# A change to a kernel

A Trainium2 kernel in raw Bass. Each change is traced through the code before it is run; then its result is given, and at the end why.

## The inputs

From the reference program:

~~~python
kernel_name = 'mk_prb_d1_jaxref_r8_616b84'
~~~

The reference program's inputs, by name, type and shape:

~~~text
L0_attn_x: float32 [4, 512, 128]
L0_attn_w_qkv: float32 [384, 128]
L0_attn_w_proj: float32 [128, 128]
L0_attn_b_proj: float32 [128]
L0_attn_rel_bias_table: float32 [32, 16]
L0_ffn_q_nw: float32 [255, 128]
L0_ffn_q_nb: float32 [255]
L0_ffn_q_w1: float32 [256, 128, 16]
L0_ffn_q_b1: float32 [256, 16]
L0_ffn_q_w2: float32 [256, 16, 128]
L0_ffn_q_b2: float32 [256, 128]
L0_ffn_k_nw: float32 [255, 128]
L0_ffn_k_nb: float32 [255]
L0_ffn_k_w1: float32 [256, 128, 16]
L0_ffn_k_b1: float32 [256, 16]
L0_ffn_k_w2: float32 [256, 16, 128]
L0_ffn_k_b2: float32 [256, 128]
L0_ffn_v_nw: float32 [255, 128]
L0_ffn_v_nb: float32 [255]
L0_ffn_v_w1: float32 [256, 128, 16]
L0_ffn_v_b1: float32 [256, 16]
L0_ffn_v_w2: float32 [256, 16, 128]
L0_ffn_v_b2: float32 [256, 128]
L0_ffn_f_nw: float32 [255, 128]
L0_ffn_f_nb: float32 [255]
L0_ffn_f_w1: float32 [256, 128, 16]
L0_ffn_f_b1: float32 [256, 16]
L0_ffn_f_w2: float32 [256, 16, 128]
L0_ffn_f_b2: float32 [256, 128]
~~~

## The kernel

This version passes the check below. Parts that the changes do not touch are left out, as marked.

~~~python
from contextlib import ExitStack
import concourse.bass as bass
from concourse import mybir
F32 = mybir.dt.float32
F32R = mybir.dt.float32r
BF16 = mybir.dt.bfloat16
I32 = mybir.dt.int32
ALU = mybir.AluOpType
ACT = mybir.ActivationFunctionType
X = mybir.AxisListType.X
P = 128
NB, NS = 4, 512
KT = NS // P
NT = NB * KT
H, D = 16, 8
HG = 4
HR = P // HG
NG = H // HG
BUCKETS = 32
SAT = 92
WIN = P + 2 * SAT
STRIP = 2 * NS - P
LEAVES, LW, NODES = 256, 16, 256
LB = P // LW
BLK = LEAVES // LB
TILES = NT + BLK
GT = 4
LOGIT_BANKS = ((2, 3), (4, 5))
PATH_BANKS = (6, 7)
CELL = LEAVES // 8 + 1
CHUNKS = 4
GROUPS = TILES // GT
NTREE = 3
TF = 3
ROW = P + 1
WROW = 2 * P + 1
U = HG * KT
LAG = 4
SLOTS = U + LAG
EARLY = 2
WEIGH_AT = 6
EPS_LN, EPS_SD = 1e-5, 1e-5
LOWEST = -3.0e38
C_ID, C_LQ, C_LK, C_HEAD, C_ONE, C_LEAF, C_B8, C_T, C_REV, C_N = 0, 128, 129, 130, 134, 138, 139, 171, 172, 300
CREDIT = {"ks": 1, "km": 1, "max": 2, "acc": 1, "osb": 1, "pv": 8, "p2": 17, "ot": 1, "pr": 1, "at": 1, "ex": 2,
          "yl": 1, "hr": 1, "hh": 1, "hm": 1, "mk": 1, "yy": 1, "st": 16}
STEPS = NB * NG
STAGE_AT = {"x": 0, "h": 2, "m": 3, "y": 5}
EVERY = 4
TREES_FROM, QK_FROM, ATT_FROM, ROUTE_FROM, F_FROM = -16, 131, 139, 174, 226
ATT_PE, ATT_DVE, ATT_ACT = {"s": 0, "p": 2, "o": 3}, {"s": 0, "o": 3}, {"s": 1, "p": 2}
def slot_of(n, at):
    return n * SLOTS + at
def stages(slot_):
    found = []
    for what, d in STAGE_AT.items():
        for first, start, count in ((0, TREES_FROM, NTREE * GROUPS), (NTREE * GROUPS, F_FROM, GROUPS)):
            k, rest = divmod(slot_ - start - d, EVERY)
            if rest == 0 and 0 <= k < count:
                found.append((what, first + k))
    return found
def qk_at(slot_):
    t = slot_ - QK_FROM
    return [t] if 0 <= t < 2 * NB else []
def attend(delays, slot_):
    return [(k, i) for i in range(NT) for k, d in reversed(delays.items()) if ATT_FROM + 2 * i + d == slot_]
def window(kt):
    return max(0, P * kt - SAT), min(NS, P * kt + P + SAT)
def backward(a):
    (step, n), (one, cols) = a.ap
    return bass.AP(tensor=a.tensor, offset=a.offset + one * (cols - 1), ap=[[step, n], [-one, cols]])
def build(nc, x, wq, wk, wv, wp, bp, table, onehot, cf, cb, nw, nb, wl, b2, out):
    bias_hi = nc.dram_tensor("bias_hi", [H, 2 * NS], F32).ap()
    bias_lo = nc.dram_tensor("bias_lo", [H, 2 * NS], F32).ap()
    bias_bf = nc.dram_tensor("bias_bf", [H, 2 * NS], BF16).ap()
    xs = [nc.dram_tensor(f"xs{t}", [TILES * P, ROW], F32).ap() for t in range(2)]
    ys = [nc.dram_tensor(f"ys{t}", [TILES * P, P], F32).ap() for t in range(NTREE)]
    ctx = ExitStack()
    with ctx:
        def sb(name, shape, dt=F32):
            return ctx.enter_context(nc.sbuf_tensor(name, shape, dt))
        xnT = sb("xnT", [P, NB * NS])
# ... lines 83 to 85 left out
        qs = sb("qs", [P, 2, NS], F32R)
        km = sb("km", [P, 2, HG, NS], F32R)
        ks = sb("ks", [P, NS])
        pt = sb("pt", [P, 2, HG, NS])
        osb = sb("osb", [P, NS])
        v_all = sb("v_all", [P, NT, P])
# ... lines 92 to 99 left out
        wq_s = sb("wq_s", [P, NG, P])
        wk_s = sb("wk_s", [P, NG, P])
# ... lines 102 to 109 left out
        lkc = sb("lkc", [P, 1])
        fc = sb("fc", [P, 2, H])
        fb = sb("fb", [P, 3, H], BF16)
        kl = sb("kl", [P, NG, P], BF16)
        kr = sb("kr", [P, NS], BF16)
        hmask = sb("hmask", [P, HG])
# ... lines 116 to 131 left out
        sm = sb("sm", [P, 5, BLK])
        flat = lambda a: a.rearrange("p a b -> p (a b)")
        t1, t2, t3 = flat(pt[:, 0]), flat(pt[:, 1]), flat(yt[:, 0])
        xn2T = flat(yt[:, 1])
        nodes = flat(v_all[:])
        path_bf = b_pT[:].bitcast(BF16)
        paths = path_bf[:, 0:2 * LEAVES].rearrange("p (h l) -> p h l", h=2)
        blks = path_bf[:, 2 * LEAVES:2 * LEAVES + 2 * (BLK + 2)].rearrange("p (h l) -> p h l", h=2)
        bitsT = flat(yt[:, 2]).bitcast(BF16).rearrange("p (h t) -> p h t", h=2)
        leafT = flat(yt[:, 0]).bitcast(BF16).rearrange("p (h t) -> p h t", h=2)
        nw_f, nb_f = flat(xTs[:])[:, 0:NODES], flat(xTs[:])[:, NODES:2 * NODES]
        yT, bits_f, work_f = flat(yt[:, 0]), flat(yt[:, 1]), flat(yt[:, 2])
        tok = lambda a: a.rearrange("p (t c) -> p t c", c=P)
        f_hi = km[0:H, 0, 0:2].rearrange("p a b -> p (a b)")
        f_lo = km[0:H, 0, 2:4].rearrange("p a b -> p (a b)")
        f_bf = attT[0:H, :].bitcast(BF16)
        bpb = att[:, 0, :]
        tab_s = osb[0:BUCKETS, 0:H]
        nb_rows = osb[0:2 * (NTREE + 1), P:2 * P]
        qT = [flat(t[:]) for t in (xTs, hr, hm, yl)]
        kT = wt[:].rearrange("p a b c -> p (a b c)")
        b_ex = [xl[:].rearrange("p a b c -> p (a b c)")[:, i * NS:(i + 1) * NS] for i in range(2)]
        ps = ctx.enter_context(nc.psum_tensor("ps", [P, 8, NS], F32))
        OB, WB = 4, 6
        BB = {"x": 5, "h": 5, "m": 7, "y": 7}
        FB = (BB["x"], BB["m"])
        VB = (2, 3, 4, 5)
        XB = (4, 5, 0, 1)
        PJ = (1, 0)
        bank = lambda i: ps[:, i, :]
        S = {n: ctx.enter_context(nc.semaphore(n)) for n in (
            "d_ew0 d_ew1 d_ew2 d_ew3 d_x d_c d_w d_u d_b d_f d_z d_n d_sc tc pa oh hb pop nbt d_nb z_mx pl tab_in d_far aug lkc mxc "
            "sl tick rt_in rt_out ones ln_m ln_r ln_sub ln_sq ln_out xT_ps xT_sb xnT_sb tab_ps tab_sb v_ps v_sb lg bit oh5 rk rt id wsc "
            "proj p1 mt p2 pv ot at pr h ex osb ats vr qs ks km max qs2 rc norm acc "
            "lx0 lx1 lw0 lw1 st xT xTs hh hr mk hm yy yl d_nf yT_ps yT_sb "
            "g_y g_v0 g_v1 g_v2 g_v3 g_b g_o0 g_o1 g_o2 g_o3 t_ps t_sb s_ps s_mx s_ex pT_ps pT_sb o_ps y_sb y_add dv d_out").split()}
        LX, LW_ = (S["lx0"], S["lx1"]), (S["lw0"], S["lw1"])
        block = ctx.enter_context(nc.Block())
        @block.sync
        def _(sp):
            for n, k in CREDIT.items():
                sp.sem_inc(S[n], k)
# ... lines 174 to 176 left out
            for i, t in enumerate((xTs, hr)):
                sp.dma_start(flat(t[0:BUCKETS]), onehot[:, i * NS:(i + 1) * NS]).then_inc(S["d_f"], 16)
            sp.dma_start(tab_s, table).then_inc(S["d_f"], 16)
            sp.dma_start(nb_rows, bass.AP(tensor=nb.tensor, offset=0, ap=[[P, 2 * (NTREE + 1)], [1, P]])).then_inc(S["d_nb"], 16)
            for i, bucket in enumerate((BUCKETS // 2 - 1, BUCKETS - 1)):
                sp.dma_start(far[:, i, :], bass.AP(tensor=table.tensor, offset=bucket * H, ap=[[0, P], [1, H]])
                             ).then_inc(S["d_far"], 16)
            sp.dma_start(bpb, bass.AP(tensor=bp.tensor, offset=0, ap=[[0, P], [1, P]])).then_inc(S["d_w"], 16)
            for dst, src in ((wv_s, wv), (wp_s, wp), (wq_s, wq), (wk_s, wk)):
                sp.dma_start(dst[:], src).then_inc(S["d_w"], 16)
            sp.dma_start(nodes[:, 0:NTREE * NODES].rearrange("p (a n) -> p a n", n=NODES), nw[:, 0:NTREE, :]).then_inc(S["d_n"], 16)
            sp.wait_ge(S["z_mx"], 1)
            n = 3
            zeros = flat(mx[:])[:, 0:n * ROW].unsqueeze(1).to_broadcast([P, TILES // n, n * ROW])
            for t in range(2):
                sp.dma_start(xs[t].rearrange("(p a r) c -> p a (r c)", p=P, r=n),
                             zeros).then_inc(S["d_z"], 16)
            sp.wait_ge(S["tab_sb"], 3)
            sp.dma_start(bias_hi, f_hi.bitcast(F32)).then_inc(S["d_b"], 16)
            sp.dma_start(bias_lo, f_lo.bitcast(F32)).then_inc(S["d_b"], 16)
            sp.dma_start(bias_bf, f_bf).then_inc(S["d_b"], 16)
            sp.wait_ge(S["d_b"], 48)
            for dst, tab in ((u_hi, bias_hi), (u_lo, bias_lo)):
                sp.dma_start(dst[:].bitcast(F32), bass.AP(tensor=tab.tensor, offset=NS - P - SAT,
# ... lines 201 to 203 left out
            def rows(n):
                t, m = divmod(n, GROUPS)
                sp.dma_start(xl[:, n % 2], xs[t % 2][m * GT * P:(m + 1) * GT * P, :].rearrange("(t p) c -> p t c", p=P)
                             ).then_inc(LX[n % 2], 16)
            def blocks(n):
                return [sp.value_load(ew[0:1, n * GT + k:n * GT + k + 1], min_val=0, max_val=4 * BLK - 1) for k in range(GT)]
            def weights(block_of, par):
                for k, e in enumerate(block_of):
                    sp.dma_start(wt[:, par, k, :], wl[bass.ds(e, 1), :, :].rearrange("a p c -> p (a c)")).then_inc(LW_[par], 16)
# ... lines 213 to 255 left out
        def _(pool):
            pool.memset(flat(mx[:]), 0.0).then_inc(S["z_mx"], 1)
            pool.memset(xr[:, :, P:ROW], 0.0).then_inc(S["ones"], 1)
            pool.memset(v_aug[:].rearrange("p a b c d -> p (a b c d)"), 1.0).then_inc(S["ones"], 1)
            done = [0]
            def settle(ins):
                done[0] += 1
                ins.then_inc(S["pl"], 1)
                pool.wait_ge(S["pl"], done[0])
            G = nc.gpsimd
            def far_rows():
# ... lines 267 to 282 left out
                settle(G.tensor_tensor(lkc[:], lkc[:], rowm[:, 29:30], ALU.subtract))
                G.tensor_tensor(lkc[:], lkc[:], rowm[:, 30:31], ALU.subtract).then_inc(S["lkc"], 1)
                settle(G.memset(hmask[:], 0.0))
                for j in range(HG):
# ... lines 287 to 295 left out
                pool.sem_inc(S["aug"], 1)
# ... lines 297 to 325 left out
            def left_rows():
                settle(G.memset(left[:].rearrange("p a b -> p (a b)"), -1.0))
                settle(G.affine_select(left[:], left[:], [[-P, KT], [P, KT - 1]], ALU.is_ge, 0.0,
                                       base=P - SAT - 1, channel_multiplier=-1))
                pool.wait_ge(S["d_z"], 32)
                for k in range(2 * HG):
                    c = HR * (k // 2) + 25 + 3 * (k % 2)
                    G.tensor_copy(mx[:, :, c:c + 3], left[:]).then_inc(S["mxc"], 1)
            def scatter(t):
                pool.wait_ge(S["sl"], t + 1)
                if t >= 2:
                    pool.wait_ge(S["mk"], GROUPS * (t - 1) + CREDIT["mk"])
                settle(G.tensor_copy(xr[:, :, P], part_of[:, t, :]))
                for k in range(NT):
                    pool.indirect_dma_start(out=xs[t % 2][:, :], out_offset=bass.IndirectOffsetOnAxis(ap=slot[:, t, k:k + 1], axis=0),
                                            in_=xr[:, k, :], in_offset=None).then_inc(S["d_sc"], 16)
                pool.wait_ge(S["d_sc"], 16 * NT * (t + 1))
            def fetch(dst, src, idx, op, done):
                pool.indirect_dma_start(out=dst, out_offset=None, in_=src[:, :],
                                        in_offset=bass.IndirectOffsetOnAxis(ap=idx, axis=0), compute_op=op).then_inc(done, 16)
            def gather_b2(t):
                for k in range(NT):
                    fetch(yt[:, t, k, :], b2, leaf[:, t, k:k + 1], ALU.bypass, S["g_b"])
            def gather(t):
                pool.wait_ge(S["g_b"], 16 * NT * (t + 1))
                pool.wait_ge(S["st"], 16 * GROUPS * (t + 1) + CREDIT["st"])
                for k in range(NT):
                    fetch(yt[:, t, k, :], ys[t], slot[:, t, k:k + 1], ALU.add, S["g_y"] if t < 2 else S[f"g_v{k // KT}"])
                if t < 2:
                    pool.wait_ge(S["g_y"], 16 * NT * (t + 1))
# ... lines 356 to 360 left out
            far_rows()
            pool.wait_ge(S["d_w"], 16 * 5)
            pool.wait_ge(S["ln_sub"], 1)
            pool.wait_ge(S["ln_sq"], 1)
            nc.gpsimd.tensor_tensor(acc[:], acc[:], bpb.unsqueeze(1).to_broadcast([P, NT, P]), ALU.add).then_inc(S["wsc"], 1)
            left_rows()
            scatter(0)
# ... lines 368 to 389 left out
        def _(dve):
            V = nc.vector
            count = [0]
            def then(ins):
                count[0] += 1
                ins.then_inc(S["dv"], 1)
                dve.wait_ge(S["dv"], count[0])
            col = lambda c, n=1: cst[:, c:c + n]
            lg_bank = lambda k: bank(k).rearrange("p (t n) -> p t n", n=NODES)
            HT = NT // 2
            rev = ps[0:H, WB:WB + 2, :]
            two = lambda a: a.rearrange("p (a b) -> p a b", a=2)
            def table_high():
                dve.wait_ge(S["tab_ps"], 1)
                V.tensor_copy(two(f_hi), rev).then_inc(S["tab_sb"], 1)
            def table_low():
                dve.wait_ge(S["tab_sb"], 1)
                V.tensor_tensor(two(f_lo), rev, two(f_hi).bitcast(F32), ALU.subtract).then_inc(S["tab_sb"], 1)
                V.tensor_copy(two(f_bf), rev).then_inc(S["tab_sb"], 1)
            def inverse_root(k, nth):
                v, r, e = st[:, k, :], st[:, 6, :], st[:, 7, :]
                dve.wait_ge(S["rt_in"], nth)
                dve.wait_ge(S["rt_out"], nth)
                then(V.reciprocal(r, st[:, 5, :]))
                then(V.tensor_tensor(e, r, r, ALU.mult))
                then(V.tensor_tensor(e, e, v, ALU.mult))
                then(V.tensor_scalar(e, e, -0.5, 1.5, ALU.mult, ALU.add))
                then(V.tensor_tensor(v, r, e, ALU.mult))
# ... lines 418 to 458 left out
            for k in range(4):
                dve.wait_ge(S["xT_ps"], k + 1)
                V.tensor_copy(xnT[:, k * NS:(k + 1) * NS], bank(k)).then_inc(S["xnT_sb"], 1)
            table_low()
            dve.wait_ge(S["d_w"], 16 * 5)
            dve.wait_ge(S["d_c"], 32)
            V.tensor_copy(rev_r[:], col(C_REV, P)).then_inc(S["wsc"], 1)
            V.tensor_scalar(wq_s[:], wq_s[:], float(D) ** -0.5, None, ALU.mult).then_inc(S["wsc"], 1)
            dve.wait_ge(S["ones"], 2)
            def decide(t, nbv, bits, work, where):
# ... lines 469 to 509 left out
            def ranked(t, work, rank):
                here = work.bitcast(BF16)[:, 30 * NT:62 * NT].rearrange("p (t n) -> p t n", n=BLK)
                dve.wait_ge(S["rk"], t + 1)
                c = lambda i, n=BLK: sm[:, i, 0:n]
                then(V.tensor_scalar(whole[:], ps[:, rank[1], 0:BLK], float(P - 1), None, ALU.add))
                then(V.tensor_scalar(whole[:], whole[:], -P, None, ALU.bitwise_and))
                then(V.tensor_copy(c(0), whole[:]))
                yield
                V.memset(c(2), 1.0)
                then(V.memset(c(3), 0.0))
                then(V.tensor_tensor_scan(c(3), c(2), c(0), 0.0, ALU.mult, ALU.add))
                then(V.tensor_tensor(c(1), c(3), c(0), ALU.subtract))
                rows = work[:, 32 * NT:64 * NT].rearrange("p (t n) -> p t n", n=BLK)
                V.tensor_tensor(rows, bank(rank[0]).rearrange("p (t n) -> p t n", n=BLK),
                                c(1).unsqueeze(1).to_broadcast([P, NT, BLK]), ALU.add).then_inc(S["rt"], 1)
                dve.wait_ge(S["rt"], t + 1)
                yield
                then(V.tensor_tensor(rows, rows, here, ALU.mult))
                then(V.tensor_reduce(st[:, 5, :], rows, X, ALU.add))
                V.tensor_copy(slot[:, t, :], st[:, 5, :]).then_inc(S["sl"], 1)
                then(V.tensor_scalar(c(2), c(3), col(C_T), None, ALU.is_le))
                then(V.tensor_reduce(sm[:, 4, 0:1], c(2), X, ALU.add))
                then(V.tensor_scalar(ewc[:, t:t + 1], sm[:, 4, 0:1], float(BLK - 1), float(BLK * t), ALU.min, ALU.add))
                dve.sem_inc(S["id"], 1)
            def bits_of(i):
                t, c = divmod(i, CHUNKS)
                for h in range(2):
                    dve.wait_ge(S["lg"], 2 * i + h + 1)
                    V.tensor_scalar(bitsT[:, h, c * NS:(c + 1) * NS], bank(LOGIT_BANKS[i % 2][h]), nbT[:, t, h:h + 1], None,
                                    ALU.is_gt).then_inc(S["bit"], 1)
            def places(t, work):
                cells = ps[:, 0:2, 0:NT // 2 * CELL].rearrange("p a (t n) -> p a t n", n=CELL)
                dve.wait_ge(S["hb"], t + 1)
                V.tensor_copy(work.bitcast(BF16)[:, 30 * NT:62 * NT].rearrange("p (a t n) -> p a t n", a=2, n=BLK),
                              cells[:, :, :, 0:BLK])
                then(V.tensor_scalar(leaf[:, t, :].rearrange("p (a t) -> p a t", a=2), cells[:, :, :, BLK], float(LEAVES * t), None,
                                     ALU.add))
                dve.sem_inc(S["oh5"], 1)
                then(V.tensor_scalar(part_of[:, t, :], leaf[:, t, :], LB - 1, None, ALU.bitwise_and))
            for i in range(NTREE * CHUNKS + 3):
                if i < NTREE * CHUNKS:
                    bits_of(i)
                if i == 0:
                    dve.wait_ge(S["pop"], 1)
                    V.tensor_scalar(pop[:], ps[:, PATH_BANKS[0], 0:2], -0.5, -3.0, ALU.mult, ALU.add).then_inc(S["pop"], 1)
                t, c = divmod(i, CHUNKS)
                if c == 1 and t > 0:
                    places(t - 1, t1)
                if c == 2 and t > 0:
                    for _ in ranked(t - 1, t1, (0, 1)):
                        pass
            def split_q(n, par):
                dve.wait_ge(S["h"], 2 * n + 2)
                V.scalar_tensor_tensor(qs[:, par], qs[:, par].bitcast(F32), col(C_LQ), bank(PJ[0]), ALU.mult, ALU.add
                                       ).then_inc(S["qs"], 1)
            def split_k(n, par):
                dve.wait_ge(S["h"], 2 * n + 1)
                dve.wait_ge(S["km"], HG * n + 1)
                V.scalar_tensor_tensor(ks[:], ks[:], lkc[:, 0:1], bank(PJ[1]), ALU.mult, ALU.add).then_inc(S["ks"], 1)
                dve.wait_ge(S["ks"], n + 1 + CREDIT["ks"])
                for j in range(HG):
                    V.tensor_scalar(km[:, par, j], ks[:], hmask[:, j:j + 1], None, ALU.mult).then_inc(S["km"], 1)
            def row_max(n, g, u):
                qt, j = divmod(u, HG)
                dve.wait_ge(S["p1"], U * n + u + 1)
                dve.sem_inc(S["tick"], 1)
                b0 = P * qt
                V.tensor_tensor_reduce(out=bank(u % 2), in0=bank(u % 2), in1=strip[:, HG * g + j, b0:b0 + NS],
                                       scale=1.0, scalar=LOWEST, op0=ALU.add, op1=ALU.max,
                                       accum_out=mx[:, qt, HR * j + 24:HR * j + 25]).then_inc(S["max"], 1)
            def sub_max(n, par):
                dve.wait_ge(S["mt"], n + 1)
                V.tensor_tensor(qs[:, par], qs[:, par].bitcast(F32), bank(WB), ALU.subtract).then_inc(S["qs2"], 1)
            def normalise(n, b, g):
                dve.wait_ge(S["ot"], n + 1 + CREDIT["ot"])
                if g == 0:
                    dve.wait_ge(S["at"], b + CREDIT["at"])
                o = bank(WB).rearrange("p (t j r) -> p t j r", t=KT, r=HR)
                V.reciprocal(rc[:], o[:, :, :, D]).then_inc(S["rc"], 1)
                dve.wait_ge(S["rc"], n + 1)
                a = att[:, :, g * HG * D:(g + 1) * HG * D].rearrange("p t (j d) -> p t j d", d=D)
                V.tensor_tensor(a, o[:, :, :, 0:D], rc[:].unsqueeze(3).to_broadcast([P, KT, HG, D]), ALU.mult
                                ).then_inc(S["norm"], 1)
            def add_out(b):
                dve.wait_ge(S["pr"], b + 1 + CREDIT["pr"])
                if b == NB - 1:
                    dve.wait_ge(S["y_add"], NB)
                a = acc[:, b * KT:(b + 1) * KT, :]
                V.tensor_tensor(a, a, bank(WB).rearrange("p (t c) -> p t c", c=P), ALU.add).then_inc(S["acc"], 1)
            def stage(k, n):
                if k == "m":
                    dve.wait_ge(S["mk"], n + 1 + CREDIT["mk"])
                    dve.wait_ge(S["hr"], n + 1 + CREDIT["hr"])
                    dve.wait_ge(S["yy"], n + CREDIT["yy"])
                    V.scalar_tensor_tensor(flat(hm[:]), bank(BB[k]), col(C_LEAF), flat(hr[:]), ALU.is_equal, ALU.mult
                                           ).then_inc(S["hm"], 1)
                elif k == "y":
                    dve.wait_ge(S["yy"], n + 1 + CREDIT["yy"])
                    dve.wait_ge(S["st"], 16 * n + CREDIT["st"])
                    V.tensor_copy(flat(yl[:]), bank(BB[k])).then_inc(S["yl"], 1)
            def route_y():
                for k in range(4):
                    dve.wait_ge(S["yT_ps"], k + 1)
                    V.tensor_copy(yT[:, k * NS:(k + 1) * NS], bank(FB[k % 2])).then_inc(S["yT_sb"], 1)
                    if k % 2:
                        yield
                dve.wait_ge(S["d_nf"], 32)
                then(V.tensor_scalar(nb_f, nb_f, -1.0, None, ALU.mult))
                yield
                yield from decide(TF, nb_f, bits_f.bitcast(BF16)[:, 0:NT * NODES].rearrange("p (t n) -> p t n", n=NODES), work_f,
                                  [(k, FB[k % 2]) for k in range(8)])
                yield from ranked(TF, work_f, FB)
            def attention(k, i):
                if k == "s":
                    dve.wait_ge(S["s_ps"], i + 1)
                    V.tensor_reduce(st[:, 6, i:i + 1], bank(BB["x"]), X, ALU.max, negate=True).then_inc(S["s_mx"], 1)
                else:
                    dve.wait_ge(S["o_ps"], i + 1)
                    then(V.reciprocal(st[:, 7, i:i + 1], st[:, 5, i:i + 1]))
                    V.scalar_tensor_tensor(xr[:, i, 0:P], ps[:, BB["m"], 0:P], st[:, 7, i:i + 1], xr[:, i, 0:P],
                                           ALU.mult, ALU.add).then_inc(S["y_sb"], 1)
            route_f = route_y()
            def step(n):
# ... lines 633 to 637 left out
                if nxt and g > 0:
                    split_k(n + 1, 1 - par)
                    split_q(n + 1, 1 - par)
                for at in range(SLOTS):
                    if at == 2 and g > 0:
# ... lines 643 to 648 left out
                        attention(k, i)
                    if slot_of(n, at) >= ROUTE_FROM:
                        next(route_f, None)
                if g == NG - 1:
                    if nxt:
                        sub_max(n + 1, 1 - par)
                    normalise(n, b, g)
                    if n + 2 < STEPS:
                        split_k(n + 2, par)
                        split_q(n + 2, par)
                    add_out(b)
            dve.wait_ge(S["d_u"], 48)
            dve.wait_ge(S["lkc"], 1)
            split_k(0, 0)
            split_q(0, 0)
            dve.wait_ge(S["d_z"], 32)
            for at in range(SLOTS):
                if at >= LAG:
                    row_max(0, 0, at - LAG)
                for k, i in stages(slot_of(-1, at)):
                    stage(k, i)
            sub_max(0, 0)
            split_k(1, 1)
            split_q(1, 1)
            for n in range(STEPS):
                step(n)
        @block.scalar
        def _(act):
            A = nc.scalar
            def root(nth, k):
                act.wait_ge(S["rt_in"], nth)
                A.activation(st[:, 5, :], st[:, k, :], ACT.Sqrt).then_inc(S["rt_out"], 1)
# ... lines 681 to 688 left out
            for i in range(NT // 2, NT):
                last = A.activation(tok(t1)[:, i], tok(t1)[:, i], ACT.Copy, scale=st[:, 4, i:i + 1], accum_out=st[:, 2, i:i + 1])
            last.then_inc(S["ln_out"], 1)
            root(2, 3)
# ... lines 693 to 698 left out
            for k in range(4):
                act.wait_ge(S["xT_ps"], 4 + k + 1)
                A.activation(xn2T[:, k * NS:(k + 1) * NS], bank(XB[k]), ACT.Copy).then_inc(S["xT_sb"], 1)
            def tile_blocks(t):
                act.wait_ge(S["id"], t + 1)
                act.dma_start(ew[0:1, t * TILES:(t + 1) * TILES], ewc[0:TILES, t:t + 1]).then_inc(S[f"d_ew{t}"], 16)
            act.wait_ge(S["pop"], 2)
            for i in range(NTREE * CHUNKS):
                t, c = divmod(i, CHUNKS)
                if c == 1 and t == 2:
                    tile_blocks(0)
                for h in range(2):
                    act.wait_ge(S["pa"], 2 * i + h + 1)
                    A.activation(leafT[:, h, c * NS:(c + 1) * NS], bank(PATH_BANKS[h]), ACT.Relu, bias=pop[:, h:h + 1]
                                 ).then_inc(S["oh"], 1)
            for k in range(4):
                act.wait_ge(S["v_ps"], k + 1)
                A.activation(flat(v_all[:, 4 * k:4 * k + 4, :]), bank(VB[k]), ACT.Copy).then_inc(S["v_sb"], 1)
            tile_blocks(1)
            tile_blocks(2)
            def high(n, which, par):
                act.wait_ge(S["proj"], 2 * n + 2 - which)
                if which == 0:
                    act.wait_ge(S["p2"], U * n + 1)
                    A.activation(qs[:, par], bank(PJ[0]), ACT.Copy).then_inc(S["h"], 1)
                else:
                    act.wait_ge(S["km"], HG * n + 1)
                    A.activation(ks[:].bitcast(F32R), bank(PJ[1]), ACT.Copy).then_inc(S["h"], 1)
            def values(n, b, g, par):
                act.wait_ge(S["pv"], KT * n + 4)
                A.activation(v_aug[:, par, :, :, 0:D],
                             v_all[:, b * KT:(b + 1) * KT, g * HG * D:(g + 1) * HG * D].rearrange("p t (j d) -> p t j d", d=D),
                             ACT.Copy).then_inc(S["vr"], 1)
            def exps(n, g, u):
                kt, j = divmod(u, HG)
                act.wait_ge(S["p2"], U * n + u + 1 + CREDIT["p2"])
                act.wait_ge(S["pv"], KT * n + kt - 1 + CREDIT["pv"])
                A.activation(pt[:, kt % 2, j, :], bank(2 + u % 2), ACT.Exp).then_inc(S["ex"], 1)
            def stage(k, n, par):
                if k == "x":
                    act.wait_ge(S["xT"], n + 1)
                    act.wait_ge(S["hh"], n + CREDIT["hh"])
                    A.activation(flat(xTs[:]), bank(BB[k]), ACT.Copy).then_inc(S["xTs"], 1)
                elif k == "h":
                    act.wait_ge(S["hh"], n + 1 + CREDIT["hh"])
                    act.wait_ge(S["hm"], n + CREDIT["hm"])
                    for i in range(GT):
                        last = A.activation(hr[:, i, :], ps[:, BB[k], i * P:(i + 1) * P],
                                            ACT.Relu if n < NTREE * GROUPS else ACT.Gelu, bias=wt[:, par, i, 2 * P:WROW])
                    last.then_inc(S["hr"], 1)
            def qk_out(t):
                act.wait_ge(S["t_ps"], t + 1)
                if t == 2 * NB - 2:
                    act.wait_ge(S["st"], 16 * NTREE * GROUPS + CREDIT["st"])
                b_ = t // 2
                A.activation(kT[:, b_ * NS:(b_ + 1) * NS] if t % 2 else qT[b_], bank(BB["xm"[t % 2]]), ACT.Copy,
                             scale=1.0 if t % 2 else float(P) ** -0.5).then_inc(S["t_sb"], 1)
            def attention(k, i):
                if k == "s":
                    act.wait_ge(S["s_mx"], i + 1)
                    if i >= 2:
                        act.wait_ge(S["pT_ps"], i - 1)
                    A.activation(b_ex[i % 2], bank(BB["x"]), ACT.Exp, bias=st[:, 6, i:i + 1], accum_out=st[:, 5, i:i + 1]
                                 ).then_inc(S["s_ex"], 1)
                else:
                    act.wait_ge(S["pT_ps"], i + 1)
                    if i >= 1:
                        act.wait_ge(S["o_ps"], i)
                    A.activation(b_pT[:], bank(BB["m"]), ACT.Copy).then_inc(S["pT_sb"], 1)
            def step(n):
                b, g = divmod(n, NG)
# ... lines 770 to 786 left out
                act.wait_ge(S["ot"], n + CREDIT["ot"])
                A.activation(osb[:], bank(OB), ACT.Copy).then_inc(S["osb"], 1)
                if g == NG - 1:
                    if n + 2 < STEPS:
                        high(n + 2, 1, 1)
                        high(n + 2, 0, 1)
                    if nxt:
                        for u in range(EARLY - 1):
                            exps(n + 1, 0, u)
                    act.wait_ge(S["at"], b + 1 + CREDIT["at"])
                    act.wait_ge(S["pr"], b + CREDIT["pr"])
                    A.activation(attT[:], bank(WB), ACT.Copy).then_inc(S["ats"], 1)
            act.wait_ge(S["ones"], 2)
            act.wait_ge(S["d_b"], 48)
            high(0, 1, 0)
            high(0, 0, 0)
            values(0, 0, 0, 0)
            act.wait_ge(S["wsc"], 3)
            for at in range(SLOTS):
                for k, i in stages(slot_of(-1, at)):
                    stage(k, i, i % 2)
            high(1, 1, 1)
            high(1, 0, 1)
            for u in range(EARLY - 1):
                exps(0, 0, u)
            for n in range(STEPS):
                step(n)
        @block.tensor
        def _(pe):
            T = nc.tensor
            ident = cst[:, C_ID:C_ID + P]
            quarter = lambda b_, k: ps[:, b_, k * P:(k + 1) * P]
            pe.wait_ge(S["tab_in"], 1)
            for i, t in enumerate((xTs, hr)):
                b_ = WB + i
                last = T.matmul(ps[0:H, b_, :], tab_s, flat(t[0:BUCKETS]), start=True, stop=True)
            last.then_inc(S["tab_ps"], 1)
            pe.wait_ge(S["d_c"], 32)
# ... lines 825 to 827 left out
            def transposes(src, banks, halves):
                for k, b_ in enumerate(banks):
                    if k % 2 == 0:
                        pe.wait_ge(S["ln_out"], halves)
                    if halves == 4 and k >= 2:
                        pe.wait_ge(S["xnT_sb"], k - 1)
                    for i in range(4):
                        last = T.transpose(quarter(b_, i), src(4 * k + i), ident)
                    last.then_inc(S["xT_ps"], 1)
# ... lines 837 to 840 left out
            def logits(i):
                t, c = divmod(i, CHUNKS)
                if i >= 2:
                    pe.wait_ge(S["bit"], 2 * i - 2)
                for h in range(2):
                    T.matmul(bank(LOGIT_BANKS[i % 2][h]), nws[t][:, h * P:(h + 1) * P], xn2T[:, c * NS:(c + 1) * NS],
                             start=True, stop=True).then_inc(S["lg"], 1)
            def follow(i):
                c = i % CHUNKS
                pe.wait_ge(S["bit"], 2 * i + 2)
                if i == 0:
                    pe.wait_ge(S["pop"], 2)
                else:
                    pe.wait_ge(S["oh"], 2 * i)
                for h in range(2):
                    for k in range(2):
                        last = T.matmul(bank(PATH_BANKS[h]), paths[:, k, h * P:(h + 1) * P], bitsT[:, k, c * NS:(c + 1) * NS],
                                        start=k == 0, stop=k == 1)
                    last.then_inc(S["pa"], 1)
            def settled(i):
                t, c = divmod(i, CHUNKS)
                pe.wait_ge(S["oh"], 2 * i + 2)
                if c == 0 and t > 0:
                    pe.wait_ge(S["rt"], t)
                for k in range(4 * c, 4 * c + 4):
                    half, n = divmod(k, NT // 2)
                    for h in range(2):
                        last = T.matmul(ps[:, half, n * CELL:(n + 1) * CELL], leafT[:, h, k * P:(k + 1) * P], blks[:, h, 0:CELL],
                                        start=h == 0, stop=h == 1)
                if c == CHUNKS - 1:
                    last.then_inc(S["hb"], 1)
            def ranks(t, work, rank):
                wb = work.bitcast(BF16)
                o = wb[:, 30 * NT:62 * NT].rearrange("p (t n) -> p t n", n=BLK)
                tri, ones = cbt[:, 0], cbt[:, 1]
                pe.wait_ge(S["oh5"], t + 1)
                T.matmul(bank(rank[0]), tri, wb[:, 30 * NT:62 * NT], start=True, stop=False)
                for i in range(NT - 1):
                    T.matmul(ps[:, rank[0], (i + 1) * BLK:], ones, o[:, i:i + 1, :].to_broadcast([P, NT - 1 - i, BLK]),
                             start=False, stop=i == NT - 2)
                for i in range(NT):
                    last = T.matmul(ps[:, rank[1], 0:BLK], ones, o[:, i, :], start=i == 0, stop=i == NT - 1)
                last.then_inc(S["rk"], 1)
            pe.wait_ge(S["xnT_sb"], 4)
            pe.wait_ge(S["xT_sb"], 4)
            pe.wait_ge(S["d_n"], 16)
            def ancestors():
                pe.wait_ge(S["tc"], 1)
                pe.wait_ge(S["tab_sb"], 3)
                for h in range(2):
                    for k in range(2):
                        last = T.matmul(ps[:, PATH_BANKS[0], h:h + 1], paths[:, k, h * P:(h + 1) * P], cbt[:, 1, 0:1],
                                        start=k == 0, stop=k == 1)
                last.then_inc(S["pop"], 1)
            for i in range(NTREE * CHUNKS + 3):
                if i < NTREE * CHUNKS:
                    logits(i)
                if i == 0:
                    ancestors()
                t, c = divmod(i, CHUNKS)
                if c == 2 and t > 0:
                    ranks(t - 1, t1, (0, 1))
                if 1 <= i <= NTREE * CHUNKS:
                    follow(i - 1)
                if 2 <= i <= NTREE * CHUNKS + 1:
                    settled(i - 2)
            pe.wait_ge(S["d_w"], 16 * 5)
            for k in range(4):
                for i in range(4):
                    last = T.matmul(quarter(VB[k], i), xnT[:, (4 * k + i) * P:(4 * k + i + 1) * P], wv_s[:], start=True, stop=True)
                last.then_inc(S["v_ps"], 1)
            pe.wait_ge(S["v_sb"], 4)
            def project(n, b, g, which):
                last = T.matmul(bank(PJ[which]), (wq_s, wk_s)[which][:, g, :], xnT[:, b * NS:(b + 1) * NS],
                                start=True, stop=which == 0)
                if which:
                    last = T.matmul(bank(PJ[1]), kl[:, g, :], kr[:], start=False, stop=True)
                last.then_inc(S["proj"], 1)
            def scores_q(n, u, par):
                qt, j = divmod(u, HG)
                if u == 0:
                    pe.wait_ge(S["qs"], n + 1)
                if u < HG:
                    pe.wait_ge(S["km"], HG * n + j + 1 + CREDIT["km"])
                pe.wait_ge(S["max"], U * n + u - 1 + CREDIT["max"])
                T.matmul(bank(u % 2), qs[:, par, qt * P:(qt + 1) * P], backward(km[:, par, j, :]), start=True, stop=True
                         ).then_inc(S["p1"], 1)
            def scores_k(n, g, u, par):
                kt, j = divmod(u, HG)
                if u == 0:
                    pe.wait_ge(S["qs2"], n + 1)
                pe.wait_ge(S["ex"], U * n + u - 1 + CREDIT["ex"])
                lo, hi = window(kt)
                u0 = lo - P * kt + SAT
                T.matmul(bank(2 + u % 2), km[:, par, j, kt * P:(kt + 1) * P], qs[:, par, :], start=True, stop=False)
                for half, stop in ((u_hi, False), (u_lo, True)):
                    last = T.matmul(ps[:, 2 + u % 2, lo:hi], rev_r[:], half[:, HG * g + j, u0:u0 + hi - lo], start=False, stop=stop)
                last.then_inc(S["p2"], 1)
            def weigh(n, kt, par):
                pe.wait_ge(S["ex"], U * n + HG * kt + HG + CREDIT["ex"])
                if kt == 0:
                    pe.wait_ge(S["vr"], n + 1)
                    pe.wait_ge(S["osb"], n + CREDIT["osb"])
                for j in range(HG):
                    last = T.matmul(ps[HR * j:HR * j + HR, OB, :], v_aug[:, par, kt, j, :], pt[:, kt % 2, j, :],
                                    start=kt == 0, stop=kt == KT - 1)
                last.then_inc(S["pv"], 1)
# ... lines 948 to 960 left out
            def tokens_first(n):
                pe.wait_ge(S["osb"], n + 1 + CREDIT["osb"])
                if n + 1 < STEPS:
                    pe.wait_ge(S["qs2"], n + 2)
                else:
                    pe.wait_ge(S["norm"], n)
                for k in range(KT):
                    last = T.transpose(quarter(WB, k), osb[:, k * P:(k + 1) * P], ident)
                last.then_inc(S["ot"], 1)
            def output(b, following):
                pe.wait_ge(S["norm"], b * NG + NG)
                for k in range(KT):
                    last = T.transpose(quarter(WB, k), att[:, k, :], ident)
                last.then_inc(S["at"], 1)
                if following is not None:
                    scores_k(following, 0, EARLY - 1, 0)
                pe.wait_ge(S["ats"], b + 1)
                for k in range(KT):
                    last = T.matmul(quarter(WB, k), attT[:, k * P:(k + 1) * P], wp_s[:], start=True, stop=True)
                last.then_inc(S["pr"], 1)
# ... lines 981 to 1004 left out
            def qk_in(t):
                if t == 0:
                    pe.wait_ge(S["hr"], NTREE * GROUPS + CREDIT["hr"])
                    pe.wait_ge(S["g_y"], 16 * NT * 2)
                elif t == 1:
                    pe.wait_ge(S["yl"], NTREE * GROUPS + CREDIT["yl"])
                else:
                    pe.wait_ge(S["t_sb"], t - 1)
                for i in range(KT):
                    last = T.transpose(quarter(BB["xm"[t % 2]], i), yt[:, t % 2, t // 2 * KT + i, :], ident)
                last.then_inc(S["t_ps"], 1)
            def y_transposed(k):
                if k < 2:
                    pe.wait_ge(S["y_sb"], NT)
                else:
                    pe.wait_ge(S["yT_sb"], k - 1)
                for i in range(4):
                    last = T.transpose(quarter(FB[k % 2], i), xr[:, 4 * k + i, 0:P], ident)
                last.then_inc(S["yT_ps"], 1)
            def y_logits(k):
                if k < 2:
                    pe.wait_ge(S["yT_sb"], 4)
                    pe.wait_ge(S["d_nf"], 32)
                else:
                    pe.wait_ge(S["bit"], 8 * TF + k - 1)
                for i in range(2):
                    last = T.matmul(ps[:, FB[k % 2], i * NODES:(i + 1) * NODES], yT[:, (2 * k + i) * P:(2 * k + i + 1) * P],
                                    nw_f, start=True, stop=True)
                last.then_inc(S["lg"], 1)
# ... lines 1034 to 1057 left out
            def route_y(after):
                for k in {0: (0, 1), 1: (2, 3)}.get(after, ()):
                    y_transposed(k)
                for k in {3: (0, 1), 4: (2,), 5: (3,), 6: (4,), 7: (5,), 8: (6,), 9: (7,)}.get(after, ()):
                    y_logits(k)
                if after == 14:
                    ranks(TF, work_f, FB)
            def step(n):
# ... lines 1066 to 1072 left out
                for at in range(SLOTS):
                    if (EARLY if g == 0 else 0) <= at < U:
                        scores_k(n, g, at, par)
                    if at == 0 and nxt and g > 0:
                        project(n + 1, (n + 1) // NG, (n + 1) % NG, 0)
                    if at == 2 and g > 0:
                        tokens_first(n - 1)
# ... lines 1080 to 1089 left out
                    route_y(slot_of(n, at) - ROUTE_FROM)
                if g == NG - 1:
                    if nxt:
                        max_rows(n + 1)
                    if n + 2 < STEPS:
                        project(n + 2, b + 1, 1, 1)
                        project(n + 2, b + 1, 1, 0)
                    tokens_first(n)
                    if nxt:
                        for u in range(EARLY - 1):
                            scores_k(n + 1, 0, u, 0)
                    output(b, n + 1 if nxt else None)
            pe.wait_ge(S["wsc"], 3)
            pe.wait_ge(S["aug"], 1)
            pe.wait_ge(S["rt"], NTREE)
            project(0, 0, 0, 1)
            project(0, 0, 0, 0)
            for at in range(SLOTS):
                if at >= LAG:
                    scores_q(0, at - LAG, 0)
                for k, i in stages(slot_of(-1, at)):
                    stage(k, i, i % 2)
            max_rows(0)
            project(1, 0, 1, 1)
            project(1, 0, 1, 0)
            pe.wait_ge(S["d_u"], 48)
            for u in range(EARLY):
                scores_k(0, 0, u, 0)
            for n in range(STEPS):
                step(n)
def bucket_of(distance):
    import numpy as np
    edges = np.array([1, 2, 3, 4, 5, 6, 7, 8, 12, 16, 23, 32, 46, 64, 91])
    return (distance > 0) * (BUCKETS // 2) + np.searchsorted(edges, np.abs(distance), side="right")
def constants():
# ... lines 1125 to 1127 left out
    c[:, C_ID:C_ID + P] = np.eye(P)
    c[:, C_LQ] = -((p % HR >= 2 * D) & (p % HR < 3 * D)).astype(np.float32)
    c[:, C_LK] = -((p % HR >= D) & (p % HR < 2 * D)).astype(np.float32)
    for j in range(HG):
# ... lines 1132 to 1141 left out
def kernel(**inp):
# ... lines 1143 to 1149 left out
    def spread(w_part, parts):
        o = np.zeros((P, NG, HG, HR), np.float32)
        v = w_part.T.reshape(P, NG, HG, D)
        for k in range(parts):
            o[:, :, :, k * D:(k + 1) * D] = v
        return o.reshape(P, NG, P)
# ... lines 1156 to 1175 left out
    args = [nc.dram_tensor(f"in_{k}", v.shape, mybir.dt.from_np(v.dtype), kind="ExternalInput").ap() for k, v in arrays.items()]
    out = nc.dram_tensor("out", (NB, NS, P), F32, kind="ExternalOutput").ap()
# ... lines 1178 to 1181 left out
~~~

## The check

Each version is built for the chip and then run in the instruction-level simulator with its race detector on. The run must end, and the outputs must be finite and agree with the reference within bounds. A version can fail by a data race, a semaphore race, a deadlock, NaN or inf, wrong values, a read of memory that it has not written, or a refusal by the build. The simulator fills memory that was never written with NaN and refuses most reads of bytes that still belong to an earlier tile. The race detector takes semaphore waits and drains, with what follows from them, as order. Queue order serves between TensorE's matmuls and transposes, except in the row-tile case below; on another engine it does not order a compute instruction's write after an earlier compute instruction's read, whatever the distance. It also counts as data races, when nothing orders them, two engines on one PSUM bank and 32-partition quadrant, reads included; two matmuls from different row tiles of one tiling mode into one bank and quadrant; and two Pool instructions in which different Q7 cores both read or both write the same 16 partitions, the cores being counted from each operand's start partition. A wait on an engine's compute instruction covers its earlier compute instructions. Most reads of SBUF or PSUM bytes last written under another tensor's name are refused, padding included.

## Change 1, to the kernel above

~~~diff
--- before.py
+++ after.py
@@ -158,6 +158,7 @@
         VB = (2, 3, 4, 5)
         XB = (4, 5, 0, 1)
         PJ = (1, 0)
+        pj = lambda n, which: PATH_BANKS[which] if n == 0 else PJ[which]
         bank = lambda i: ps[:, i, :]
         S = {n: ctx.enter_context(nc.semaphore(n)) for n in (
             "d_ew0 d_ew1 d_ew2 d_ew3 d_x d_c d_w d_u d_b d_f d_z d_n d_sc tc pa oh hb pop nbt d_nb z_mx pl tab_in d_far aug lkc mxc "
@@ -537,6 +538,17 @@
                     dve.wait_ge(S["lg"], 2 * i + h + 1)
                     V.tensor_scalar(bitsT[:, h, c * NS:(c + 1) * NS], bank(LOGIT_BANKS[i % 2][h]), nbT[:, t, h:h + 1], None,
                                     ALU.is_gt).then_inc(S["bit"], 1)
+            def split_q(n, par):
+                dve.wait_ge(S["h"], 2 * n + 2)
+                V.scalar_tensor_tensor(qs[:, par], qs[:, par].bitcast(F32), col(C_LQ), bank(pj(n, 0)), ALU.mult, ALU.add
+                                       ).then_inc(S["qs"], 1)
+            def split_k(n, par):
+                dve.wait_ge(S["h"], 2 * n + 1)
+                dve.wait_ge(S["km"], HG * n + 1)
+                V.scalar_tensor_tensor(ks[:], ks[:], lkc[:, 0:1], bank(pj(n, 1)), ALU.mult, ALU.add).then_inc(S["ks"], 1)
+                dve.wait_ge(S["ks"], n + 1 + CREDIT["ks"])
+                for j in range(HG):
+                    V.tensor_scalar(km[:, par, j], ks[:], hmask[:, j:j + 1], None, ALU.mult).then_inc(S["km"], 1)
             def places(t, work):
                 cells = ps[:, 0:2, 0:NT // 2 * CELL].rearrange("p a (t n) -> p a t n", n=CELL)
                 dve.wait_ge(S["hb"], t + 1)
@@ -555,20 +567,14 @@
                 t, c = divmod(i, CHUNKS)
                 if c == 1 and t > 0:
                     places(t - 1, t1)
+                    if t == NTREE:
+                        dve.wait_ge(S["d_b"], 48)
+                        dve.wait_ge(S["lkc"], 1)
+                        split_k(0, 0)
+                        split_q(0, 0)
                 if c == 2 and t > 0:
                     for _ in ranked(t - 1, t1, (0, 1)):
                         pass
-            def split_q(n, par):
-                dve.wait_ge(S["h"], 2 * n + 2)
-                V.scalar_tensor_tensor(qs[:, par], qs[:, par].bitcast(F32), col(C_LQ), bank(PJ[0]), ALU.mult, ALU.add
-                                       ).then_inc(S["qs"], 1)
-            def split_k(n, par):
-                dve.wait_ge(S["h"], 2 * n + 1)
-                dve.wait_ge(S["km"], HG * n + 1)
-                V.scalar_tensor_tensor(ks[:], ks[:], lkc[:, 0:1], bank(PJ[1]), ALU.mult, ALU.add).then_inc(S["ks"], 1)
-                dve.wait_ge(S["ks"], n + 1 + CREDIT["ks"])
-                for j in range(HG):
-                    V.tensor_scalar(km[:, par, j], ks[:], hmask[:, j:j + 1], None, ALU.mult).then_inc(S["km"], 1)
             def row_max(n, g, u):
                 qt, j = divmod(u, HG)
                 dve.wait_ge(S["p1"], U * n + u + 1)
@@ -658,9 +664,6 @@
                         split_q(n + 2, par)
                     add_out(b)
             dve.wait_ge(S["d_u"], 48)
-            dve.wait_ge(S["lkc"], 1)
-            split_k(0, 0)
-            split_q(0, 0)
             dve.wait_ge(S["d_z"], 32)
             for at in range(SLOTS):
                 if at >= LAG:
@@ -711,19 +714,14 @@
                     act.wait_ge(S["pa"], 2 * i + h + 1)
                     A.activation(leafT[:, h, c * NS:(c + 1) * NS], bank(PATH_BANKS[h]), ACT.Relu, bias=pop[:, h:h + 1]
                                  ).then_inc(S["oh"], 1)
-            for k in range(4):
-                act.wait_ge(S["v_ps"], k + 1)
-                A.activation(flat(v_all[:, 4 * k:4 * k + 4, :]), bank(VB[k]), ACT.Copy).then_inc(S["v_sb"], 1)
-            tile_blocks(1)
-            tile_blocks(2)
             def high(n, which, par):
                 act.wait_ge(S["proj"], 2 * n + 2 - which)
                 if which == 0:
                     act.wait_ge(S["p2"], U * n + 1)
-                    A.activation(qs[:, par], bank(PJ[0]), ACT.Copy).then_inc(S["h"], 1)
+                    A.activation(qs[:, par], bank(pj(n, 0)), ACT.Copy).then_inc(S["h"], 1)
                 else:
                     act.wait_ge(S["km"], HG * n + 1)
-                    A.activation(ks[:].bitcast(F32R), bank(PJ[1]), ACT.Copy).then_inc(S["h"], 1)
+                    A.activation(ks[:].bitcast(F32R), bank(pj(n, 1)), ACT.Copy).then_inc(S["h"], 1)
             def values(n, b, g, par):
                 act.wait_ge(S["pv"], KT * n + 4)
                 A.activation(v_aug[:, par, :, :, 0:D],
@@ -800,6 +798,12 @@
             act.wait_ge(S["d_b"], 48)
             high(0, 1, 0)
             high(0, 0, 0)
+            for k in range(4):
+                act.wait_ge(S["v_ps"], k + 1)
+                A.activation(flat(v_all[:, 4 * k:4 * k + 4, :]), bank(VB[k]), ACT.Copy).then_inc(S["v_sb"], 1)
+            tile_blocks(1)
+            tile_blocks(2)
+            act.wait_ge(S["v_sb"], 4)
             values(0, 0, 0, 0)
             act.wait_ge(S["wsc"], 3)
             for at in range(SLOTS):
@@ -884,6 +888,12 @@
             pe.wait_ge(S["xnT_sb"], 4)
             pe.wait_ge(S["xT_sb"], 4)
             pe.wait_ge(S["d_n"], 16)
+            def project(n, b, g, which):
+                last = T.matmul(bank(pj(n, which)), (wq_s, wk_s)[which][:, g, :], xnT[:, b * NS:(b + 1) * NS],
+                                start=True, stop=which == 0)
+                if which:
+                    last = T.matmul(bank(pj(n, 1)), kl[:, g, :], kr[:], start=False, stop=True)
+                last.then_inc(S["proj"], 1)
             def ancestors():
                 pe.wait_ge(S["tc"], 1)
                 pe.wait_ge(S["tab_sb"], 3)
@@ -904,18 +914,18 @@
                     follow(i - 1)
                 if 2 <= i <= NTREE * CHUNKS + 1:
                     settled(i - 2)
+                if i == NTREE * CHUNKS + 1:
+                    pe.wait_ge(S["d_w"], 16 * 5)
+                    pe.wait_ge(S["wsc"], 3)
+                    pe.wait_ge(S["aug"], 1)
+                    project(0, 0, 0, 1)
+                    project(0, 0, 0, 0)
             pe.wait_ge(S["d_w"], 16 * 5)
             for k in range(4):
                 for i in range(4):
                     last = T.matmul(quarter(VB[k], i), xnT[:, (4 * k + i) * P:(4 * k + i + 1) * P], wv_s[:], start=True, stop=True)
                 last.then_inc(S["v_ps"], 1)
             pe.wait_ge(S["v_sb"], 4)
-            def project(n, b, g, which):
-                last = T.matmul(bank(PJ[which]), (wq_s, wk_s)[which][:, g, :], xnT[:, b * NS:(b + 1) * NS],
-                                start=True, stop=which == 0)
-                if which:
-                    last = T.matmul(bank(PJ[1]), kl[:, g, :], kr[:], start=False, stop=True)
-                last.then_inc(S["proj"], 1)
             def scores_q(n, u, par):
                 qt, j = divmod(u, HG)
                 if u == 0:
@@ -1099,11 +1109,7 @@
                         for u in range(EARLY - 1):
                             scores_k(n + 1, 0, u, 0)
                     output(b, n + 1 if nxt else None)
-            pe.wait_ge(S["wsc"], 3)
-            pe.wait_ge(S["aug"], 1)
             pe.wait_ge(S["rt"], NTREE)
-            project(0, 0, 0, 1)
-            project(0, 0, 0, 0)
             for at in range(SLOTS):
                 if at >= LAG:
                     scores_q(0, at - LAG, 0)
~~~

### Trace

1. Hunks in order.
- A new helper `pj(n, which)` gives bank 6 or 7 (`PATH_BANKS`) for n = 0, otherwise `PJ` = (1, 0).
- DVE `split_q`/`split_k` are defined earlier and read `bank(pj(...))`.
- DVE at c == 1, t == 3 (i = 13) waits d_b 48 and lkc 1, then runs `split_k(0, 0)` and `split_q(0, 0)`. These touch ks, km[:, 0], qs[:, 0], and banks 7 and 6. The old calls and the old lkc wait after the d_u wait are removed.
- ACT `high` reads `pj`. The v_all copies and `tile_blocks(1)`, `tile_blocks(2)` move behind `high(0, ...)`, and a wait for v_sb 4 is added before `values`.
- PE `project` moves up and writes `pj` banks. `project(0, 0, 0, 1)` and `project(0, 0, 0, 0)` run at i = 13 behind waits d_w 80, wsc 3 and aug 1. The old pair and its wsc/aug waits are removed, while `rt` >= 3 stays.

2. Are banks 6 and 7 free when PE projects at i = 13? Their last writer is `follow(11)` at i = 12, on the same TensorE queue. Their last readers are the ACT Relus of i = 11, which bring oh to 24. At i = 13 PE first runs `settled(11)`, which waits `oh >= 2*11 + 2 = 24`, and only then projects. DVE's earlier reads of these banks are `pop` (PE waited pop 2 at `follow(0)`) and the bias table (`ancestors` waits tab_sb 3). No foreign read is left open.

3. Are the projection operands ready? xnT was waited for through xnT_sb 4 before the loop. wk_s and wv_s are covered by d_w 80. The scaled wq_s is one of the three wsc increments (rev_r, wq_s, Pool's acc add), so wsc 3 needs all of them. kl and kr belong to the Pool row building closed by `pool.sem_inc(S["aug"], 1)`. Part of far_rows is left out, so its exact writes are not visible, but the same aug wait still stands directly before the projections.

4. Bank 7 takes two matmuls: start=True, then kl/kr with start=False, stop=True. Only the last increments proj, giving 1, and bank 6 then gives 2. The first clears bank 7's written bits for all quadrants, and nothing else has a group open there. The bank 6 group is single. The Trainium skill's PSUM page confines the clear to one bank, so the accumulation is intact.

5. ACT side. After its 12 loop trips it waits ones 2 and d_b 48. `high(0, 1, 0)` waits proj >= 1 and km >= 1 (credit 1), then reads bank 7 into ks. `high(0, 0, 0)` waits proj >= 2 and p2 >= 1 (credit 17), then reads bank 6 into qs[:, 0]. PE may still be writing bank 6 while ACT reads bank 7, but those are different banks. The write and read bank numbers agree: which = 1 is bank 7 in `project`, `high` and `split_k`, and which = 0 is bank 6 throughout.

6. DVE side at i = 13. `places(2, t1)` waits hb 3, from `settled(11)`. `split_k` waits h >= 1 and reads bank 7 and ks. ACT may meanwhile read bank 6, with no shared bank. It then waits ks >= 0 + 1 + 1 = 2 (credit 1 plus its own increment) and writes four km slices. `split_q` waits h >= 2, by which time ACT has finished bank 6.

7. Does an early km write destroy the bias table? f_hi and f_lo lie in km[0:16, 0]. Their readers are the two DMAs counted in d_b; the third DMA reads attT. The sum is 48, and DVE now waits for 48 itself. DVE's own f_hi/f_lo accesses precede tab_sb 3, on which those DMAs depend. The overwrite is ordered.

8. hmask is memset after the instruction that increments lkc, so would lkc alone be too weak? It would be. But h >= 1 follows proj >= 1, which follows PE's aug wait, and aug is incremented after the hmask memset and the loop over j. Lines inside that loop are left out; the chain to aug is the one that ordered this read before. lkc itself is waited for directly.

9. Is there a cycle? PE at i = 13 needs aug and wsc from Pool. The printed Pool order is far_rows, the acc add, left_rows, `scatter(0)`, and `scatter(0)` needs only sl 1, from `ranked(0)` at i = 6. ACT's `high` needs only the projections, and DVE's splits need only ACT. Then DVE `ranked(2)` at i = 14 needs rk 3 from PE `ranks(2)`, which needs oh5 3, already given inside `places(2)`. PE's value matmuls need no later ACT work. ACT then supplies v_sb 4, `tile_blocks(1)` needs id 2 (i = 10), and `tile_blocks(2)` needs id 3 from `ranked(2)`. DVE reaches that because `high` precedes it on ACT. Nothing closes on itself.

10. Concurrent work after the projections: PE `ranks(2)` uses banks 0 and 1, the values use banks 2 to 5, DVE splits read 7 and 6, and ACT copies 2 to 5. All are disjoint. `ranks(2)` overwrites the cells in banks 0 and 1 only after oh5 3, which is past DVE's `then` on the leaf read. The bit waits in `follow` closed DVE's reads of 2 to 5 before the values.

11. Who next overwrites banks 7 and 6? SLOTS = 20, so the preamble covers slots -20 to -1. Stage x starts at -16 (at = 4), h at -14, m (bank 7) at -13, y (bank 7) at -11. At at = 4 PE first issues `scores_q(0, 0, 0)`, which waits qs >= 1. qs has no credit, so this is `split_q(0, 0)` complete, and a wait on a DVE instruction covers the earlier `split_k`. ACT's reads precede through h. The stage body is partly left out, but it follows this wait in queue order. Bank 6 is next needed by `max_rows(0)`, later still.

12. Removed ordering: `values(0, ...)` formerly saw v_all through PE's v_sb wait before proj. Now proj comes early, but `act.wait_ge(S["v_sb"], 4)` stands before it, so the same-engine read is fenced. v_all aliases `nodes`; the overwrites wait for v_ps, after every logits matmul.

13. `scores_q(0, ...)` writes banks 0 and 1. `pe.wait_ge(S["rt"], NTREE)` remains, and rt 3 comes from DVE's last bank 0 read, with bank 1's read before it. For n = 1, `high(1, 1, 1)` waits km >= 5, all four slices of n = 0, so ks is not reused early. `pj(1, ...)` returns the old banks.

14. Other users of qs, ks and km during the tree phase: the printed aliases place work in pt, yt, b_pT and v_all, and only f_hi/f_lo in km. New operands keep the same dtypes and engines, with one PSUM input per DVE op.

15. Weighing: the riskiest new access is the projection into banks 6 and 7 during the tree phase. It is closed before the write by `oh >= 24` and afterwards by the `qs` wait in `scores_q`. The hmask read hangs on aug through proj and h. No fault follows from the printed lines, and what remains is hidden code in far_rows, decide and stage. The forecast is that this version will pass.

Verdict before the run: it passes the check (chance of passing: 88 in 100).

### Result

The version passed the check. It also gave the right result on a Trainium2 chip.

## Why change 1 passed

A near version failed with a data race:

~~~text
RaceCondition: Single-core race (core 0)
READ(v_all) without proper synchronization with prior op WRITE(v_all) which is Activation instruction #67, but this READ is only synchronized with Activation instructions through #66.
Prior Instruction I-5762 : ACT Activation wait:S[v_ps]>=1 out=[dt.float32@v_all_set:[[2048, 128], [1, 512]]] in=[dt.float32@ps_set+1024:[[4096, 128], [1, 512]], 0, 1, 0] func=ActivationFunctionType.Copy  update:S[v_sb]++1
Current Instruction I-5774 : ACT Activation wait:S[pv]>=4 out=[dt.float32@v_aug_set:[[1024, 128], [32, 16], [1, 8]]] in=[dt.float32@v_all_set:[[2048, 128], [128, 4], [1, 32]], 0, 1, 0] func=ActivationFunctionType.Copy  update:S[vr]++1
~~~

From that version to this one:

~~~diff
--- before.py
+++ after.py
@@ -804,4 +804,5 @@
             tile_blocks(1)
             tile_blocks(2)
+            act.wait_ge(S["v_sb"], 4)
             values(0, 0, 0, 0)
             act.wait_ge(S["wsc"], 3)
~~~

The easiest place to break was the ACT queue. Before the change, `values(0, 0, 0, 0)` came after `high(0, 1, 0)`, whose proj wait followed PE's `pe.wait_ge(S["v_sb"], 4)`, so the v_all copies were ordered before the read. Now PE projects at i = 13, before the value matmuls, and proj says nothing about v_all. The copies stand just ahead of `values`, whose own wait, `pv >= 4`, is met by the credit of 8.

`act.wait_ge(S["v_sb"], 4)` restores the order: four copies, four increments. The near version lacks that single line. Its message names the pair: I-5762, the copy from bank 2 that increments v_sb, and I-5774, the v_aug copy that reads v_all; it shows ACT synchronized only through #66 while the write is #67. The rule comes from the check and the message: on an engine other than TensorE, queue order does not stand for completion. The Trainium skill's page "VectorE: DVE Perf Modes" reports a measured stale same-engine read for a ScalarE accumulator output used as the next op's scale; this exact copy pair was not run on a chip without the wait.

The moved projections stay safe through `oh` reaching 24 before banks 6 and 7 are written.

The trace in hindsight. The forecast was right. Step 12 decided it: it found the lost v_sb chain and the line that replaces it; steps 2 and 11 close the bank reuse.

Step 12's "the overwrites wait for v_ps, after every logits matmul" holds for the tree logits, which are the ones that matter: `y_logits` comes later but reads `nw_f` in xTs, not `nodes`. Step 10's "All are disjoint" is false for one pair: the value matmuls write banks 2 to 5 and the ACT copies read those same banks. What keeps them apart is that each copy waits for its own bank's v_ps increment. Step 10 says "The bit waits in `follow` closed DVE's reads of 2 to 5": `follow(11)` waits 24, all 24 increments, which holds.

Steps 3, 8 and 11 rest partly on left-out lines of far_rows, `stage` and `max_rows`; the pass settles those doubts for the simulator. Step 15 ranked the bank reuse as riskiest, whereas the near failure was in v_all.

To carry over. When a matmul whose semaphore also carried the order of an earlier same-engine write is hoisted, list every read that leaned on that chain and check that each still comes behind a wait or an explicit drain that covers the write, even between neighbours on the ScalarE queue.
